# A change to a kernel

A Trainium2 kernel in raw Bass. Each change is traced through the code before it is run; then its result is given, and at the end why.

## The inputs

From the reference program:

~~~python
kernel_name = 'mk_vit_tower_cls_d1_tok_img512_r4_04ffef'
~~~

The reference program's inputs, by name, type and shape:

~~~text
x: float32 [64, 2, 104, 104]
cls_tok: float32 [1, 1, 128]
L0_tok_gamma: float32 [10, 104, 104]
L0_tok_beta: float32 [10, 104, 104]
L0_tok_W: float32 [128, 10, 8, 8]
L0_tok_b: float32 [128]
L0_attn_x_mark_enc: float32 [32, 128, 4]
L0_attn_x_dec: float32 [32, 64, 128]
L0_attn_x_mark_dec: float32 [32, 64, 4]
L0_attn_edge_index: int32 [2, 1024]
L0_attn_W1: float32 [1, 4]
L0_attn_b1: float32 [4]
L0_attn_W2: float32 [4, 4]
L0_attn_b2: float32 [4]
L0_attn_Wp: float32 [128, 640]
L0_attn_bp: float32 [128]
L0_ffn_ln_g: float32 [128]
L0_ffn_ln_b: float32 [128]
L0_ffn_Wq: float32 [128, 128]
L0_ffn_Wk: float32 [128, 128]
L0_ffn_Wv: float32 [128, 128]
L0_ffn_Wo: float32 [128, 128]
L0_ffn_qn_g: float32 [64]
L0_ffn_kn_g: float32 [64]
L0_ffn_gate_W: float32 [128, 8]
L0_ffn_gate_b: float32 [8]
L0_ffn_W1: float32 [8, 128, 512]
L0_ffn_b1: float32 [8, 512]
L0_ffn_W2: float32 [8, 512, 128]
L0_ffn_b2: float32 [8, 128]
~~~

## The kernel

This version passes the check below. Parts that the changes do not touch are left out, as marked.

~~~python
from contextlib import ExitStack
import concourse.bass as bass
from concourse import mybir
F32 = mybir.dt.float32
F16 = mybir.dt.float16
I32 = mybir.dt.int32
ALU = mybir.AluOpType
ACT = mybir.ActivationFunctionType
AX = mybir.AxisListType
B, C, S = 64, 2, 104
HP, PATCH = 4, 8
NP = S // PATCH
# ... lines 13 to 15 left out
D = 128
TOK = NP * NP + 1
NB = 4
G = B // NB
T = NB * TOK
TH = T // 2
QC = TOK // 2
TILES = T // QC
H, DH = 2, 64
E, FF = 8, 512
CH = FF // D
SLOTS = E * CH
LAG = 2
EPS_TOK, EPS_LN, EPS_L2 = 1e-7, 1e-5, 1e-12
EDGES = 1024
# ... lines 31 to 36 stand in the diff
CELLS = NG1 * NG1
R1, R0 = 4, 3
COL_B1, COL_TB, COL_BP, COL_LNG, COL_LNB, COL_CLS, COL_QN, COL_KN = 0, 32, 33, 34, 35, 36, 37, 38
PACK_A = {"gamma": SHIFTS * NP * NP, "conv_w": SHIFTS * D}
PACK_B = {"beta": SHIFTS * NP * NP, "cols": 39, "scal": 28, "wp": 5 * D, "wv_t": D, "wo": D, "wq": D,
          "wk": D, "gate_w": E, "gate_b": E, "b2": D}
def vit_tower(nc, cells1, cells0, pack_a, pack_b, edge, w1, w2, out):
    with ExitStack() as ctx:
        def sb(name, shape, dt=F32):
            return ctx.enter_context(nc.sbuf_tensor(name, shape, dt))
        def sem(name):
            return ctx.enter_context(nc.semaphore(name))
        bank = [ctx.enter_context(nc.psum_tensor(f"pair{i}", [128, 2, 512], F32)) for i in range(4)]
        hid_ps = bank[0:2]
        eo_ps = bank[2]
        fr_ps = bank[3]
        def flat(pair):
            return pair[:, :, :].rearrange("p b n -> p (b n)")
        def halves(ps):
            return ps[:, :, 0:TH]
        def two(ap):
            return ap.rearrange("p (b n) -> p b n", b=2)
# ... lines 59 to 71 left out
        gate_ws, gate_bs, b2_s = packs["gate_w"], packs["gate_b"][0:QC, :], packs["b2"][0:E, :]
        area = sb("area", [128, AREA])
        stage_all = sb("stage_sb", [128, NST * FF])
        stage = [stage_all[:, i * FF:(i + 1) * FF] for i in range(NST)]
        ident = sb("ident", [128, 128])
        ident16 = sb("ident16", [128, 128], F16)
        mean_m = sb("mean_m", [128, 128])
        count_m = sb("count_m", [128, 128])
        head_m = sb("head_m", [128, 128])
        mask = sb("mask", [QC, QC], mybir.dt.bfloat16)
        identb = sb("identb", [QC, QC], mybir.dt.bfloat16)
        conv_u = sb("conv_u", [128, NP * NP])
        conv_b = sb("conv_b", [128, NP * NP])
        adj_t = sb("adj_t", [128, 128])
# ... lines 86 to 92 stand in the diff
        edge_f = sb("edge_f", [128, 2 * EK])
        deg = sb("deg", [128, 4])
        stat = sb("stat", [128, 8 * B])
        img = sb("img", [128, 2 * B])
        rq = sb("rq", [QC, NB * 4])
        qn = sb("qn", [QC, NB * 4])
        mx = sb("mx", [QC, NB * 4])
        nbias = sb("nbias", [QC, NB * 4])
# ... lines 101 to 104 left out
        gts = sb("gts", [QC, TILES * E])
        gm = sb("gm", [QC, TILES * 2])
        gt_t = sb("gt_t", [E, T])
        gate_dram = nc.dram_tensor("gate_scratch", (E, T), F32, kind="Internal").ap()
        at = [0]
        def take(n, whole=area):
            at[0] += n
            return whole[:, at[0] - n:at[0]]
        N1, N0 = NG1 * B, NP * B
        row1 = [take(N1) for _ in range(R1)]
        row0 = [take(N0) for _ in range(R0)]
        sq1 = [take(N1) for _ in range(2)]
        sq0 = [take(N0) for _ in range(2)]
        ax1, as1, ax0, as0 = take(N1), take(N1), take(N0), take(N0)
        xg = [[take(N0) for _ in range(SHIFTS)] for _ in range(2)]
        assert at[0] <= AREA
        at[0] = 0
        oh = take(2 * EK * D // 2, stage_all).bitcast(F16)
# ... lines 123 to 138 stand in the diff
        yh, yl = take(T // 2).bitcast(F16), take(T // 2).bitcast(F16)
        assert at[0] <= AREA, at[0]
        consts_ready, pack_a_in, pack_b_in, edge_in = map(sem, ("consts_ready", "pack_a_in", "pack_b_in", "edge_in"))
        row1_in = [sem(f"row1_in{k}") for k in range(R1)]
        row0_in = [sem(f"row0_in{k}") for k in range(R0)]
        xsum_done, xsq_done, sqsum1_done, sqsum0_done = map(
            sem, ("xsum_done", "xsq_done", "sqsum1_done", "sqsum0_done"))
        fix_step, fixed = map(sem, ("fix_step", "fixed"))
        wstage_in, whi_done, wlo_done = map(sem, ("wstage_in", "whi_done", "wlo_done"))
        pe_prep, act_prep, dve_prep, pool_prep = map(sem, ("pe_prep", "act_prep", "dve_prep", "pool_prep"))
# ... lines 149 to 161 stand in the diff
        yh_ready, yl_ready = map(sem, ("yh_ready", "yl_ready"))
        logit_ps, lg_step, lge_ready, gate_step = map(sem, ("logit_ps", "lg_step", "lge_ready", "gate_step"))
        gt_ps, gt_ready, gate_out = map(sem, ("gt_ps", "gt_ready", "gate_out"))
        gate_in = [sem(f"gate_in{n}") for n in range(2)]
# ... lines 166 to 172 stand in the diff
            return two(ht[:, bass.ds(g * T, T)])
        SCORE = H * 3 * QC
        def score_at(h, c):
            return h * 3 * QC + c * QC, (c + 1) * QC
        def score_ps_at(b):
            return hid_ps[b // 2][0:QC, :, (b % 2) * 3 * QC:(b % 2 + 1) * 3 * QC]
# ... lines 179 to 184 left out
        def _(sp):
# ... lines 186 to 210 left out
            def gates(g, later=True):
                sp.wait_ge(gt_ready, g + 1)
                sp.dma_start(gate_dram, gt_t[:, :]).then_inc(gate_out, 16)
                sp.wait_ge(gate_out, 16 * (g + 1))
                if later:
                    sp.wait_ge(tmp_ready, g * E)
                for n in range(2):
                    e0, e1 = n * (E // 2), (n + 1) * (E // 2)
                    sp.dma_start(gbc[:, e0 * T:e1 * T], gate_dram[e0:e1, :].rearrange("e t -> (e t)")
                                 .partition_broadcast(128)).then_inc(gate_in[n], 16)
# ... lines 221 to 230 left out
        def _(pool):
# ... lines 232 to 299 left out
        def _(act):
            act.dma_start(edge_i[:, :], edge).then_inc(edge_in, 16)
            act.dma_start(packs["pack_b"][:, :], pack_b).then_inc(pack_b_in, 16)
            def prep_evac():
                act.wait_ge(pe_prep, 1)
                nc.scalar.activation(conv_u[:, :], hid_ps[0][:, 0, 0:NP * NP], ACT.Copy).then_inc(act_prep, 1)
                nc.scalar.activation(conv_b[:, :], hid_ps[0][:, 1, 0:NP * NP], ACT.Identity,
                                     bias=col(COL_TB)).then_inc(act_prep, 1)
                act.wait_ge(dve_prep, 1)
                nc.scalar.activation(deg[:, 1:2], deg[:, 0:1], ACT.Sqrt).then_inc(act_prep, 1)
                act.wait_ge(pe_prep, 4)
                nc.scalar.activation(adj, eo_ps[:, 0, 0:128], ACT.Copy).then_inc(act_prep, 1)
                act.wait_ge(pe_prep, 6)
                nc.scalar.activation(gcn_c[:, :], eo_ps[:, 0, 128:129], ACT.Identity,
                                     bias=col(COL_BP)).then_inc(act_prep, 1)
# ... lines 315 to 321 stand in the diff
                    act.wait_ge(sqsum1_done, a - 1)
                nc.scalar.activation(sq1[a % 2], row1[a % R1], ACT.Square).then_inc(xsq_done, 1)
            def squares0(p):
                act.wait_ge(row0_in[p % R0], 16 * (p // R0 + 1))
                if p >= 2:
                    act.wait_ge(sqsum0_done, p - 1)
                nc.scalar.activation(sq0[p % 2], row0[p % R0], ACT.Square).then_inc(xsq_done, 1)
# ... lines 329 to 341 left out
            tokens_out(NP - 1)
            act.wait_ge(pack_b_in, 16)
            nc.scalar.activation(ht[:, :].rearrange("p (b t) -> p t b", t=TOK)[:, 0, :],
                                 col(COL_CLS).broadcast_to([128, B]), ACT.Copy).then_inc(tok_done, 1)
            act.wait_ge(stat_step, 14)
            nc.scalar.activation(stat[:, 5 * B:6 * B], stat[:, 4 * B:5 * B], ACT.Sqrt, bias=eps[:, 0:1]).then_inc(act_stat, 1)
            for i in range(2 * E):
                act.wait_ge(wstage_in, 16 * (i + 1))
# ... lines 350 to 393 stand in the diff
                    for h in range(H):
                        n = 4 * b + 2 * c + h
                        o0, w = score_at(h, c)
                        nc.scalar.activation(probs[:, b * SCORE + o0:b * SCORE + o0 + w],
# ... lines 398 to 414 stand in the diff
                n = g * SLOTS + slot
                act.wait_ge(hid_ps_ready, n + 1)
                if slot >= 2:
                    act.wait_ge(hlo_ready, n - 1)
                nc.scalar.activation(two(hid[slot % 2]), halves(hid_ps[slot % 2]), ACT.Gelu_apprx_tanh,
                                     bias=col(COL_B1 + slot)).then_inc(hid_ready, 1)
                if slot % 2:
                    if slot >= 3:
# ... lines 423 to 436 stand in the diff
        def _(pe):
            mm, tr = nc.tensor.matmul, nc.tensor.transpose
            pe.wait_ge(consts_ready, 1)
            pe.wait_ge(pack_a_in, 16)
            pe.wait_ge(pack_b_in, 16)
            def prepare():
                for n, src in enumerate((gam, beta)):
                    for s in range(SHIFTS):
                        last = mm(hid_ps[0][:, n, 0:NP * NP], conv_w[:, s * D:(s + 1) * D],
# ... lines 446 to 461 left out
                for h in range(H):
                    last = mm(eo_ps[:, 1, 0:D] if h == 0 else hid_ps[0][:, 0, 0:D], wv_t[h * DH:(h + 1) * DH, :],
# ... lines 464 to 468 left out
                for h in range(H):
                    last = mm(eo_ps[:, 0, 2 * D + 2:2 * D + 3], wvo[:, h * D:(h + 1) * D], col(COL_LNB),
                              start=(h == 0), stop=(h == H - 1))
                last.then_inc(pe_prep, 1)
            def conv(p):
# ... lines 474 to 476 left out
                for s in range(SHIFTS):
                    for a, b in ((0, 512), (512, N0)):
                        last = mm(flat(fr_ps)[:, a:b], conv_w[:, s * D:(s + 1) * D], xg[p % 2][s][:, a:b],
# ... lines 480 to 486 left out
            mm(hid_ps[0][:, 0, 0:2 * B], count_m[:, :], stat[:, 0:2 * B], start=True, stop=True).then_inc(pe_stat, 1)
            pe.wait_ge(tok_done, NP + 1)
            pe.wait_ge(wlo_done, 2 * E)
            def both(lhs, rhs, start=True, stop=True):
# ... lines 491 to 550 stand in the diff
                    for c in range(2):
                        w = (c + 1) * QC
                        mm(ps[:, h, c * QC:c * QC + w], qs[p, (2 * b + c) * QC:(2 * b + c + 1) * QC],
                           kb[p, b * TOK:b * TOK + w], start=True, stop=False)
                        last = mm(ps[:, h, c * QC + w - QC:c * QC + w], identb[:, :], mask[:, :], start=False, stop=True)
                last.then_inc(score_ps, 1)
            def turn_probs(g, b, later):
                pe.wait_ge(p_ready, g * NB + b + 1)
                if b >= 2:
                    pe.wait_ge(pt_ready, g * NB + b - 1)
                elif later:
                    pe.wait_ge(tmp_ready, g * E)
                for n in range(3 * H):
                    last = tr(eo_ps[0:QC, b % 2, n * QC:(n + 1) * QC],
                              probs[:, b * SCORE + n * QC:b * SCORE + (n + 1) * QC], ident[0:QC, 0:QC])
# ... lines 566 to 612 stand in the diff
                    pe.wait_ge(yl_ready, g + 1)
                elif slot >= 2 and slot % 2 == 0:
                    pe.wait_ge(hid_ready, n - 1)
                elif slot >= 2:
                    pe.wait_ge(hhi_act, g * (SLOTS // 2) + (slot - 1) // 2)
                w = slice(slot * D, (slot + 1) * D)
                for i, (lhs, rhs) in enumerate(((w1h, yh), (w1h, yl), (w1l, yh))):
                    for j in range(2):
                        last = mm(hid_ps[slot % 2][:, j, 0:TH], lhs[:, w], rhs[:, j * TH:(j + 1) * TH],
                                  start=(i == 0), stop=(i == 2))
                last.then_inc(hid_ps_ready, 1)
            def experts_out(g, m):
                n = g * SLOTS + m
                pe.wait_ge(hlo_ready, n + 1)
                if m and m % CH == 0:
                    pe.wait_ge(tmp_ready, g * E + m // CH)
                w = slice(m * D, (m + 1) * D)
                for i, (lhs, rhs) in enumerate(((w2h, hh[m % 3]), (w2h, hl[m % 3]), (w2l, hh[m % 3]))):
                    for j in range(2):
# ... lines 632 to 651 stand in the diff
        def _(dve):
            v = nc.vector
            def prepare():
                dve.wait_ge(pe_prep, 2)
                v.tensor_reduce(deg[:, 0:1], hid_ps[1][:, 0, 0:D], AX.X, ALU.add).then_inc(dve_prep, 1)
                dve.wait_ge(act_prep, 3)
                v.reciprocal(deg[:, 2:3], deg[:, 1:2]).then_inc(dve_prep, 1)
                dve.wait_ge(dve_prep, 2)
# ... lines 660 to 685 left out
            for p in range(NP):
# ... lines 687 to 693 left out
                for s, (src, c0) in enumerate(((row0[p % R0], 0), (lower, 0), (lower, 1), (upper, 0), (upper, 1))):
                    gv = gam_v[:, s, p, :].unsqueeze(2).broadcast_to([128, NP, B])
                    last = v.tensor_tensor(xg[p % 2][s].rearrange("p (j b) -> p j b", b=B),
# ... lines 697 to 727 left out
            v.reciprocal(img[:, 0:B], stat[:, 5 * B:6 * B]).then_inc(stat_step, 1)
            dve.wait_ge(stat_step, 15)
            v.scalar_tensor_tensor(img[:, B:2 * B], stat[:, 2 * B:3 * B], -1.0, img[:, 0:B],
                                   ALU.mult, ALU.mult).then_inc(stat_step, 1)
            dve.wait_ge(stat_step, 16)
# ... lines 733 to 740 stand in the diff
                                               ALU.mult, ALU.add).then_inc(fix_step, 1)
                    for b in range(NB):
                        dve.wait_ge(fix_step, NB * g + (b + 1))
                        h_b = ht[:, bass.ds(g * T + (b * TOK + 1), NP * NP)]
# ... lines 745 to 778 stand in the diff
                ps = hid_ps[m][0:QC, :, 0:2 * 3 * QC].rearrange("p h (i n) -> p i h n", i=2)
                for c in range(2):
                    v.tensor_reduce(mx4[:, c], ps[:, :, :, c * QC:(2 * c + 1) * QC],
                                    AX.X, ALU.max).then_inc(max_ready, 1)
                dve.wait_ge(max_ready, 2 * (g * (NB // 2) + m + 1))
                v.scalar_tensor_tensor(nbias[:, 8 * m:8 * m + 8], mx[:, 8 * m:8 * m + 8], -1.0,
                                       rq[:, 8 * m:8 * m + 8], ALU.mult, ALU.mult).then_inc(nb_ready, 1)
            def normalise(g, b):
# ... lines 787 to 789 left out
                for c in range(2):
                    for h in range(H):
                        o0, w = score_at(h, c)
                        p = probs[:, b * SCORE + o0:b * SCORE + o0 + w]
                        n = 4 * b + 2 * c + h
                        last = v.tensor_scalar(p, p, rs[:, n:n + 1], None, ALU.mult)
                last.then_inc(p_ready, 1)
            def turned(g, b):
                dve.wait_ge(pt_ps, g * NB + b + 1)
# ... lines 799 to 815 stand in the diff
                v.tensor_tensor(yl, y32, yh, ALU.subtract).then_inc(yl_ready, 1)
                dve.wait_ge(logit_ps, g + 1)
                lg3 = lg[:, :].rearrange("p (t e) -> p t e", e=E)
                v.tensor_tensor(lg3, eo_ps[0:QC, 0, 0:TILES * E].rearrange("p (t e) -> p t e", e=E),
                                gate_bs.unsqueeze(1).broadcast_to([QC, TILES, E]), ALU.add).then_inc(lg_step, 1)
                dve.wait_ge(lg_step, 3 * g + 1)
                v.tensor_reduce(gm[:, 0:TILES], lg3, AX.X, ALU.max).then_inc(lg_step, 1)
# ... lines 823 to 828 stand in the diff
                dve.wait_ge(gate_step, 3 * g + 1)
                v.reciprocal(gm[:, 0:TILES], gm[:, TILES:2 * TILES]).then_inc(gate_step, 1)
                dve.wait_ge(gate_step, 3 * g + 2)
# ... lines 832 to 845 stand in the diff
                if slot >= 3:
                    dve.wait_ge(chunk_used, n - 2)
                if slot % 2:
                    dve.wait_ge(hhi_act, g * (SLOTS // 2) + (slot + 1) // 2)
                else:
                    v.tensor_copy(hh[slot % 3], hid[slot % 2]).then_inc(hhi_dve, 1)
                    dve.wait_ge(hhi_dve, g * (SLOTS // 2) + slot // 2 + 1)
                v.tensor_tensor(hl[slot % 3], hid[slot % 2], hh[slot % 3], ALU.subtract).then_inc(hlo_ready, 1)
            def weigh(g, e):
                dve.wait_ge(chunk_used, g * SLOTS + (e + 1) * CH)
                dve.wait_ge(gate_in[e // (E // 2)], 16 * (g + 1))
                if e >= 2:
                    dve.wait_ge(acc_step, g * E + e - 1)
                v.tensor_tensor(two(tmp[e % 2]), halves(eo_ps), two(gbc[:, e * T:(e + 1) * T]),
                                ALU.mult).then_inc(tmp_ready, 1)
            def expert_slot(g, slot):
                if slot < SLOTS:
# ... lines 863 to 879 stand in the diff
    from concourse.bass_utils import run_bass_kernel_spmd
    def a(name):
        return np.asarray(inputs[name])
    def pack(layout, parts):
        for name, n in layout.items():
            assert parts[name].shape == (128, n), name
# ... lines 886 to 917 left out
~~~

## The check

Each version is built for the chip and then run in the instruction-level simulator with its race detector on. The run must end, and the outputs must be finite and agree with the reference within bounds. A version can fail by a data race, a semaphore race, a deadlock, NaN or inf, wrong values, a read of memory that it has not written, or a refusal by the build. The simulator fills memory that was never written with NaN and refuses most reads of bytes that still belong to an earlier tile.

## Change 1, to the kernel above

~~~diff
--- before.py
+++ after.py
@@ -31,6 +31,9 @@
 EK = EDGES // 128
 NST = 4
 AREA = 22444
+QK_SLOTS = {7: "q", 10: "k", 29: "sums"}
+EARLY_SLOTS = {4: "fix", 13: "mean", 14: "dev", 15: "sq"}
+GATE_SLOTS = {2: "turn", 4: "bias"}
 MASKED = -1e30
 COUNT = C * SHIFTS * S * S
 KP = C * PATCH * PATCH
@@ -86,7 +89,7 @@
         gcn_m = sb("gcn_m", [128, 4 * D])
         gcn_c = sb("gcn_c", [128, 1])
         wvo = sb("wvo", [128, H * D])
-        att_b = sb("att_b", [128, 3])
+        att_b = sb("att_b", [128, 4])
         gq = sb("gq", [128, 2])
         eps = sb("eps", [128, 4])
         edge_i = sb("edge_i", [128, 2 * EK], I32)
@@ -123,16 +126,16 @@
         iota_f, adj_n, adj = (take(D, stage_all) for _ in range(3))
         assert at[0] <= NST * FF
         at[0] = 0
-        dev, sq, std = take(T), take(T), take(T)
-        probs = area[0:QC, 0:NB * 6 * QC]
-        h1 = take(4 * T)
-        vp = h1[0:QC, 0:NB * 512]
-        rst, xh, qs, kb, sqq = (take(T) for _ in range(5))
-        fix = sqq[:, 0:NB * NP * NP]
+        dev, sq, h1 = take(T), take(T), take(4 * T)
+        sqk, fix = h1[:, 0:T], h1[:, T:T + NB * NP * NP]
+        rst, krst, xh, qs, kb, sqq = (take(T) for _ in range(6))
         hid = [take(T) for _ in range(2)]
         hh = [take(T // 2).bitcast(F16) for _ in range(3)]
         hl = [take(T // 2).bitcast(F16) for _ in range(3)]
         gbc = take(E * T)
+        vp = gbc[0:QC, 0:NB * 512]
+        probs = gbc[0:QC, NB * 512:NB * (512 + 6 * QC)]
+        assert NB * (512 + 6 * QC) <= (E - 1) * T
         tmp = [take(T) for _ in range(2)]
         pt = [take(6 * QC) for _ in range(2)]
         y32, acc = take(T), take(T)
@@ -149,13 +152,13 @@
         stat_step, act_stat, pe_stat, mul_done = map(sem, ("stat_step", "act_stat", "pe_stat", "mul_done"))
         conv_done, tok_done = map(sem, ("conv_done", "tok_done"))
         mean_ps, dev_ready, sq_ready, var_ps = map(sem, ("mean_ps", "dev_ready", "sq_ready", "var_ps"))
-        std_ready, rst_ready, xh_ready = map(sem, ("std_ready", "rst_ready", "xh_ready"))
+        ln1_ready, rst_ready, xh_ready = map(sem, ("ln1_ready", "rst_ready", "xh_ready"))
         g_ps, h1_ready, gcn_ps, h2_ready = map(sem, ("g_ps", "h1_ready", "gcn_ps", "h2_ready"))
         mean2_ps, dev2_ready, sq2_ready, var2_ps = map(sem, ("mean2_ps", "dev2_ready", "sq2_ready", "var2_ps"))
-        std2_ready, rst2_ready, hx_ready = map(sem, ("std2_ready", "rst2_ready", "hx_ready"))
+        ln2_ready, rst2_ready, hx_ready = map(sem, ("ln2_ready", "rst2_ready", "hx_ready"))
         q_ps, q_ready, k_ps, k_ready = map(sem, ("q_ps", "q_ready", "k_ps", "k_ready"))
-        ss_ready, ss_ps, ssd_ready = map(sem, ("ss_ready", "ss_ps", "ssd_ready"))
-        krst_ready, qk_ready = map(sem, ("krst_ready", "qk_ready"))
+        ss_ready, ss_ps, ssln_ready = map(sem, ("ss_ready", "ss_ps", "ssln_ready"))
+        krst_ready, kn_ready = map(sem, ("krst_ready", "kn_ready"))
         vp_ps, vp_ready, score_ps, max_ready = map(sem, ("vp_ps", "vp_ready", "score_ps", "max_ready"))
         nb_ready, exp_ready, rs_ready, p_ready = map(sem, ("nb_ready", "exp_ready", "rs_ready", "p_ready"))
         pt_ps, pt_ready, pv_ps, y_ready = map(sem, ("pt_ps", "pt_ready", "pv_ps", "y_ready"))
@@ -166,7 +169,7 @@
         hid_ps_ready, hid_ready, hhi_act, hhi_dve = map(sem, ("hid_ps_ready", "hid_ready", "hhi_act", "hhi_dve"))
         hlo_ready, chunk_used, tmp_ready, acc_step = map(sem, ("hlo_ready", "chunk_used", "tmp_ready", "acc_step"))
         b2_ps, acc_init, out_done = map(sem, ("b2_ps", "acc_init", "out_done"))
-        PREP_PE, PREP_ACT, PREP_POOL, PREP_DVE = 8, 8, 15 + 1 + 2 * EK, 22
+        PREP_PE, PREP_ACT, PREP_POOL, PREP_DVE = 8, 9, 15 + 1 + 2 * EK, 22
         def col(n):
             return cols[:, n:n + 1]
         def tokens(g):
@@ -315,7 +318,10 @@
                 nc.scalar.activation(wvo[:, 0:D], eo_ps[:, 1, 0:D], ACT.Copy).then_inc(act_prep, 1)
                 nc.scalar.activation(wvo[:, D:2 * D], hid_ps[0][:, 0, 0:D], ACT.Copy).then_inc(act_prep, 1)
                 act.wait_ge(pe_prep, 8)
-                nc.scalar.activation(att_b[:, :], eo_ps[:, 0, 256:259], ACT.Copy).then_inc(act_prep, 1)
+                nc.scalar.activation(att_b[:, 0:3], eo_ps[:, 0, 256:259], ACT.Copy).then_inc(act_prep, 1)
+                act.wait_ge(dve_prep, PREP_DVE)
+                nc.scalar.activation(att_b[:, 3:4], eo_ps[:, 0, 256:257], ACT.Identity,
+                                     scale=gq[:, 1:2]).then_inc(act_prep, 1)
             def squares1(a):
                 act.wait_ge(row1_in[a % R1], 16 * (a // R1 + 1))
                 if a >= 2:
@@ -350,44 +356,54 @@
                 hi = w1h if i < E else w2h
                 j = i % E
                 nc.scalar.activation(hi[:, j * FF:(j + 1) * FF], stage[i % NST], ACT.Copy).then_inc(whi_done, 1)
-            def front(g, slot):
-                if slot == 2:
+            def early(g, step):
+                if step == "sq":
                     act.wait_ge(dev_ready, g + 1)
                     nc.scalar.activation(sq, dev, ACT.Square).then_inc(sq_ready, 1)
-                if slot == 4:
+            def graph(g, step):
+                if step == "ln1":
                     act.wait_ge(var_ps, g + 1)
-                    nc.scalar.activation(two(std), halves(fr_ps), ACT.Sqrt, bias=eps[:, 1:2]).then_inc(std_ready, 1)
-                if slot in (7, 8):
+                    nc.scalar.activation(two(rst), halves(fr_ps), ACT.Ln, bias=eps[:, 1:2]).then_inc(ln1_ready, 1)
+                    act.wait_ge(ln1_ready, g + 1)
+                    nc.scalar.activation(rst, rst, ACT.Exp, scale=-0.5).then_inc(rst_ready, 1)
+                if step == "relu":
                     act.wait_ge(g_ps, g + 1)
-                    for c in (0, 1) if slot == 7 else (2, 3):
+                    for c in range(4):
                         nc.scalar.activation(two(h1[:, c * T:(c + 1) * T]), halves(fr_ps), ACT.Relu,
                                              bias=scal[:, 4 + c:5 + c], scale=scal[:, c:c + 1]).then_inc(h1_ready, 1)
-                if slot == 16:
+                if step == "sq2":
                     act.wait_ge(dev2_ready, g + 1)
                     nc.scalar.activation(sq, dev, ACT.Square).then_inc(sq2_ready, 1)
-                if slot == 18:
+                if step == "ln2":
                     act.wait_ge(var2_ps, g + 1)
-                    nc.scalar.activation(two(std), halves(fr_ps), ACT.Sqrt, bias=eps[:, 2:3],
-                                         scale=1.0 + EPS_LN).then_inc(std2_ready, 1)
-                if slot == 21:
+                    nc.scalar.activation(two(rst), halves(fr_ps), ACT.Ln, bias=eps[:, 2:3],
+                                         scale=1.0 + EPS_LN).then_inc(ln2_ready, 1)
+                    act.wait_ge(ln2_ready, g + 1)
+                    nc.scalar.activation(rst, rst, ACT.Exp, scale=-0.5).then_inc(rst2_ready, 1)
+            def queries_keys(g, step):
+                if step == "q":
                     act.wait_ge(q_ps, g + 1)
-                    nc.scalar.activation(two(qs), halves(fr_ps), ACT.Identity, bias=att_b[:, 0:1]).then_inc(q_ready, 1)
-                if slot == 23:
+                    nc.scalar.activation(two(sqq), halves(fr_ps), ACT.Square, bias=att_b[:, 0:1]).then_inc(ss_ready, 1)
+                    nc.scalar.activation(two(qs), halves(fr_ps), ACT.Identity, bias=att_b[:, 3:4],
+                                         scale=gq[:, 1:2]).then_inc(q_ready, 1)
+                if step == "k":
                     act.wait_ge(k_ps, g + 1)
+                    nc.scalar.activation(two(sqk), halves(fr_ps), ACT.Square, bias=att_b[:, 1:2]).then_inc(ss_ready, 1)
                     nc.scalar.activation(two(kb), halves(fr_ps), ACT.Identity, bias=att_b[:, 1:2]).then_inc(k_ready, 1)
-                if slot == 24:
-                    act.wait_ge(q_ready, g + 1)
-                    nc.scalar.activation(sqq, qs, ACT.Square).then_inc(ss_ready, 1)
-                    act.wait_ge(k_ready, g + 1)
-                    nc.scalar.activation(sq, kb, ACT.Square).then_inc(ss_ready, 1)
-                if slot == 26:
+                if step == "norms":
                     act.wait_ge(ss_ps, g + 1)
-                    nc.scalar.activation(two(std), halves(fr_ps), ACT.Sqrt, bias=eps[:, 3:4]).then_inc(ssd_ready, 1)
-                    nc.scalar.activation(qn[:, :], fr_ps[0:QC, 0, TH:TH + NB * 4], ACT.Sqrt,
-                                         bias=eps[0:QC, 3:4]).then_inc(ssd_ready, 1)
-            def values_evac(g, b):
+                    nc.scalar.activation(two(krst), halves(fr_ps), ACT.Ln, bias=eps[:, 3:4]).then_inc(ssln_ready, 1)
+                    nc.scalar.activation(qn[:, :], fr_ps[0:QC, 0, TH:TH + NB * 4], ACT.Ln,
+                                         bias=eps[0:QC, 3:4]).then_inc(ssln_ready, 1)
+                    act.wait_ge(ssln_ready, 2 * (g + 1))
+                    nc.scalar.activation(krst, krst, ACT.Exp, scale=-0.5).then_inc(krst_ready, 1)
+                    nc.scalar.activation(rq[:, :], qn[:, :], ACT.Exp, scale=-0.5).then_inc(krst_ready, 1)
+            def values_evac(g, b, later):
                 act.wait_ge(vp_ps, g * NB + b + 1)
-                nc.scalar.activation(vp[:, b * 512:(b + 1) * 512], fr_ps[0:QC, b % 2, :], ACT.Copy).then_inc(vp_ready, 1)
+                if b == 0 and later:
+                    act.wait_ge(tmp_ready, g * E - 1)
+                nc.scalar.activation(vp[:, b * 512:(b + 1) * 512], hid_ps[b // 2][0:QC, b % 2, :],
+                                     ACT.Copy).then_inc(vp_ready, 1)
             def exps(g, b):
                 act.wait_ge(nb_ready, g * (NB // 2) + b // 2 + 1)
                 for c in range(2):
@@ -398,17 +414,26 @@
                                              score_ps_at(b)[:, h, c * QC:c * QC + w], ACT.Exp,
                                              bias=nbias[:, n:n + 1], scale=rq[:, n:n + 1],
                                              accum_out=sm[:, n:n + 1]).then_inc(exp_ready, 1)
-            def attention(g):
-                values_evac(g, 0)
-                values_evac(g, 1)
+            def attention(g, later, ahead):
+                queries_keys(g, "norms")
+                values_evac(g, 0, later)
+                values_evac(g, 1, later)
+                if ahead:
+                    graph(g + 1, "ln1")
+                values_evac(g, 2, later)
+                values_evac(g, 3, later)
                 exps(g, 0)
                 exps(g, 1)
-                values_evac(g, 2)
-                values_evac(g, 3)
+                if ahead:
+                    graph(g + 1, "relu")
                 exps(g, 2)
                 exps(g, 3)
+                if ahead:
+                    graph(g + 1, "sq2")
                 act.wait_ge(pv_ps, NB * (g + 1))
-                nc.scalar.activation(two(y32), halves(fr_ps), ACT.Identity, bias=att_b[:, 2:3]).then_inc(y_ready, 1)
+                nc.scalar.activation(two(y32), halves(hid_ps[0]), ACT.Identity, bias=att_b[:, 2:3]).then_inc(y_ready, 1)
+                if ahead:
+                    graph(g + 1, "ln2")
                 act.wait_ge(lg_step, 3 * (g + 1))
                 nc.scalar.activation(lge[:, :], lg[:, :], ACT.Exp).then_inc(lge_ready, 1)
             def experts(g, slot):
@@ -423,14 +448,25 @@
                         act.wait_ge(chunk_used, n - 2)
                     nc.scalar.activation(two(hh[slot % 3]), halves(hid_ps[slot % 2]), ACT.Gelu_apprx_tanh,
                                          bias=col(COL_B1 + slot)).then_inc(hhi_act, 1)
-            for slot in range(SLOTS):
-                front(0, slot)
-            attention(0)
-            with act.Fori(1, G) as g:
+            def ffn(g, ahead):
                 for slot in range(SLOTS):
-                    experts(g - 1, slot)
-                    front(g, slot)
-                attention(g)
+                    experts(g, slot)
+                    if slot in QK_SLOTS:
+                        queries_keys(g + 1, QK_SLOTS[slot])
+                    if ahead and slot in EARLY_SLOTS:
+                        early(g + 2, EARLY_SLOTS[slot])
+            early(0, "sq")
+            for step in ("ln1", "relu", "sq2", "ln2"):
+                graph(0, step)
+            queries_keys(0, "q")
+            queries_keys(0, "k")
+            early(1, "sq")
+            attention(0, False, True)
+            with act.Fori(1, G - 1) as g:
+                ffn(g - 1, True)
+                attention(g, True, True)
+            ffn(G - 2, False)
+            attention(G - 1, True, False)
             for slot in range(SLOTS):
                 experts(G - 1, slot)
         @block.tensor
@@ -491,60 +527,66 @@
                 for j in range(2):
                     last = mm(fr_ps[:, j, 0:TH], lhs, rhs[:, j, :], start=start, stop=stop)
                 return last
-            def front(g, slot, first=False):
-                if slot == 1:
+            def early(g, step, later=True):
+                if step == "mean":
                     pe.wait_ge(fixed, g + 1)
-                    if not first:
-                        pe.wait_ge(acc_init, g)
+                    if later:
+                        pe.wait_ge(k_ready, g)
                     both(mean_m[:, :], tokens(g)).then_inc(mean_ps, 1)
-                if slot == 3:
+            def graph(g, step):
+                if step == "var":
                     pe.wait_ge(sq_ready, g + 1)
                     both(mean_m[:, :], two(sq)).then_inc(var_ps, 1)
-                if slot == 6:
+                if step == "edges":
                     pe.wait_ge(xh_ready, g + 1)
                     both(adj_t[:, :], two(xh)).then_inc(g_ps, 1)
-                if slot == 9:
+                if step == "plain":
                     pe.wait_ge(h1_ready, 4 * (g + 1))
                     both(wp_t[:, 0:D], two(xh), stop=False)
-                if 10 <= slot < 14:
-                    c = slot - 10
-                    last = both(gcn_m[:, c * D:(c + 1) * D], two(h1[:, c * T:(c + 1) * T]),
-                                start=False, stop=(c == 3))
-                    if c == 3:
+                if step in range(4):
+                    last = both(gcn_m[:, step * D:(step + 1) * D], two(h1[:, step * T:(step + 1) * T]),
+                                start=False, stop=(step == 3))
+                    if step == 3:
                         last.then_inc(gcn_ps, 1)
-                if slot == 15:
+                if step == "mean2":
                     pe.wait_ge(h2_ready, g + 1)
                     both(mean_m[:, :], tokens(g)).then_inc(mean2_ps, 1)
-                if slot == 17:
+                if step == "var2":
                     pe.wait_ge(sq2_ready, g + 1)
                     both(mean_m[:, :], two(sq)).then_inc(var2_ps, 1)
-                if slot == 20:
+            def queries_keys(g, step, later=True, ahead=True):
+                if step == "q":
                     pe.wait_ge(hx_ready, g + 1)
+                    if later:
+                        pe.wait_ge(acc_init, g)
                     both(wq_s, two(xh)).then_inc(q_ps, 1)
-                if slot == 22:
+                if step == "k":
                     pe.wait_ge(q_ready, g + 1)
                     both(wk_s, two(xh)).then_inc(k_ps, 1)
-                if slot == 25:
+                if step == "sums":
                     pe.wait_ge(k_ready, g + 1)
                     pe.wait_ge(ss_ready, 2 * (g + 1))
-                    both(head_m[:, :], two(sq))
+                    if ahead:
+                        pe.wait_ge(dev_ready, g + 2)
+                    both(head_m[:, :], two(sqk))
                     for t in range(TILES):
                         last = mm(fr_ps[0:QC, 0, TH + 2 * t:TH + 2 * t + 2], sqq[:, t * QC:(t + 1) * QC],
                                   head_m[:, 0:DH + 1:DH], start=True, stop=True)
                     last.then_inc(ss_ps, 1)
-            def values(g, b):
-                if b < 2:
-                    pe.wait_ge(ssd_ready, 2 * (g + 1))
-                else:
-                    pe.wait_ge(vp_ready, g * NB + b - 1)
+            def values(g, b, later):
+                if b == 0 and later:
+                    pe.wait_ge(hid_ready, g * SLOTS - 1)
+                if b == 2 and later:
+                    pe.wait_ge(hhi_act, g * (SLOTS // 2))
                 for k in range(2):
                     t = 2 * b + k
-                    last = mm(fr_ps[0:QC, b % 2, k * H * D:(k + 1) * H * D], xh[:, t * QC:(t + 1) * QC], wvo[:, :],
-                              start=True, stop=True)
+                    last = mm(hid_ps[b // 2][0:QC, b % 2, k * H * D:(k + 1) * H * D], xh[:, t * QC:(t + 1) * QC],
+                              wvo[:, :], start=True, stop=True)
                 last.then_inc(vp_ps, 1)
             def scores(g, b):
                 if b == 0:
-                    pe.wait_ge(qk_ready, 2 * (g + 1))
+                    pe.wait_ge(kn_ready, g + 1)
+                pe.wait_ge(vp_ready, g * NB + 2 * (b // 2) + 2)
                 ps = score_ps_at(b)
                 for h in range(H):
                     p = slice(h * DH, (h + 1) * DH)
@@ -566,47 +608,64 @@
                 last.then_inc(pt_ps, 1)
             def weigh(g, b):
                 pe.wait_ge(pt_ready, g * NB + b + 1)
-                if b == 0:
-                    pe.wait_ge(vp_ready, NB * (g + 1))
                 for k in range(2):
                     for h in range(H):
                         v0 = b * 512 + k * H * D + h * D
                         p0 = h * 3 * QC + k * TOK
                         y0 = (b % 2) * TOK
-                        last = mm(fr_ps[:, b // 2, y0 + k * QC:y0 + TOK], vp[:, v0:v0 + D],
+                        last = mm(hid_ps[0][:, b // 2, y0 + k * QC:y0 + TOK], vp[:, v0:v0 + D],
                                   pt[b % 2][0:QC, p0:p0 + TOK - k * QC],
                                   start=(k == 0 and h == 0), stop=(k == 1 and h == H - 1))
                 last.then_inc(pv_ps, 1)
-            def attention(g, later):
-                values(g, 0)
-                values(g, 1)
+            def gates(g, step):
+                if step == "turn":
+                    pe.wait_ge(gate_step, 3 * (g + 1))
+                    for t in range(TILES):
+                        b, m = t // NB, t % NB
+                        last = tr(fr_ps[0:E, b, m * QC:(m + 1) * QC], gts[:, t * E:(t + 1) * E], ident[0:QC, 0:QC])
+                    last.then_inc(gt_ps, 1)
+                if step == "bias":
+                    pe.wait_ge(gt_ready, g + 1)
+                    both(b2_s, two(gt_t[:, :])).then_inc(b2_ps, 1)
+            def attention(g, later, ahead):
+                if not later:
+                    values(g, 0, later)
+                    values(g, 1, later)
+                values(g, 2, later)
+                values(g, 3, later)
+                if ahead:
+                    pe.wait_ge(ssln_ready, 2 * (g + 1))
+                    graph(g + 1, "var")
                 scores(g, 0)
                 scores(g, 1)
                 scores(g, 2)
                 scores(g, 3)
-                values(g, 2)
-                values(g, 3)
+                if ahead:
+                    graph(g + 1, "edges")
                 turn_probs(g, 0, later)
                 turn_probs(g, 1, later)
+                if ahead:
+                    graph(g + 1, "plain")
                 weigh(g, 0)
+                weigh(g, 1)
+                if ahead:
+                    graph(g + 1, 0)
+                    graph(g + 1, 1)
                 turn_probs(g, 2, later)
-                weigh(g, 1)
                 turn_probs(g, 3, later)
+                if ahead:
+                    graph(g + 1, 2)
+                    graph(g + 1, 3)
                 weigh(g, 2)
                 weigh(g, 3)
+                if ahead:
+                    graph(g + 1, "mean2")
                 pe.wait_ge(y_ready, g + 1)
                 pe.wait_ge(pt_ready, NB * (g + 1))
                 for t in range(TILES):
                     last = mm(eo_ps[0:QC, 0, t * E:(t + 1) * E], y32[:, t * QC:(t + 1) * QC], gate_ws,
                               start=True, stop=True)
                 last.then_inc(logit_ps, 1)
-                pe.wait_ge(gate_step, 3 * (g + 1))
-                for t in range(TILES):
-                    b, m = t // NB, t % NB
-                    last = tr(eo_ps[0:E, b, D + m * QC:D + (m + 1) * QC], gts[:, t * E:(t + 1) * E], ident[0:QC, 0:QC])
-                last.then_inc(gt_ps, 1)
-                pe.wait_ge(gt_ready, g + 1)
-                both(b2_s, two(gt_t[:, :])).then_inc(b2_ps, 1)
             def experts_in(g, slot):
                 n = g * SLOTS + slot
                 if slot == 0:
@@ -632,20 +691,40 @@
                         last = mm(eo_ps[:, j, 0:TH], lhs[:, w], rhs[:, j * TH:(j + 1) * TH],
                                   start=(m % CH == 0 and i == 0), stop=(m % CH == CH - 1 and i == 2))
                 last.then_inc(chunk_used, 1)
-            for slot in range(SLOTS):
-                front(0, slot, first=True)
-            attention(0, False)
-            with pe.Fori(1, G) as g:
+            def ffn(g, ahead):
                 for slot in range(SLOTS + LAG):
                     if slot < SLOTS:
-                        experts_in(g - 1, slot)
-                        front(g, slot)
+                        experts_in(g, slot)
+                        if slot == 0 and ahead:
+                            graph(g + 1, "var2")
+                        if slot in GATE_SLOTS:
+                            gates(g, GATE_SLOTS[slot])
+                        if slot in QK_SLOTS:
+                            queries_keys(g + 1, QK_SLOTS[slot], ahead=ahead)
+                        if ahead and slot in EARLY_SLOTS:
+                            early(g + 2, EARLY_SLOTS[slot])
+                    else:
+                        values(g + 1, slot - SLOTS, True)
                     if slot >= LAG:
-                        experts_out(g - 1, slot - LAG)
-                attention(g, True)
+                        experts_out(g, slot - LAG)
+            early(0, "mean", later=False)
+            for step in ("var", "edges", "plain", 0, 1, 2, 3, "mean2", "var2"):
+                graph(0, step)
+            queries_keys(0, "q", later=False)
+            queries_keys(0, "k")
+            early(1, "mean")
+            queries_keys(0, "sums")
+            attention(0, False, True)
+            with pe.Fori(1, G - 1) as g:
+                ffn(g - 1, True)
+                attention(g, True, True)
+            ffn(G - 2, False)
+            attention(G - 1, True, False)
             for slot in range(SLOTS + LAG):
                 if slot < SLOTS:
                     experts_in(G - 1, slot)
+                    if slot in GATE_SLOTS:
+                        gates(G - 1, GATE_SLOTS[slot])
                 if slot >= LAG:
                     experts_out(G - 1, slot - LAG)
         @block.vector
@@ -733,8 +812,8 @@
             dve.wait_ge(act_prep, PREP_ACT)
             dve.wait_ge(tok_done, NP + 1)
             dve.wait_ge(conv_done, NP)
-            def front(g, slot):
-                if slot == 0:
+            def early(g, step):
+                if step == "fix":
                     for b in range(NB):
                         v.scalar_tensor_tensor(fix[:, b * NP * NP:(b + 1) * NP * NP], conv_u[:, :],
                                                img[:, bass.ds(g * NB + (B + b), 1)], conv_b[:, :],
@@ -745,34 +824,27 @@
                         last = v.scalar_tensor_tensor(h_b, h_b, img[:, bass.ds(g * NB + b, 1)],
                                                       fix[:, b * NP * NP:(b + 1) * NP * NP], ALU.mult, ALU.add)
                     last.then_inc(fixed, 1)
-                if slot == 1:
+                if step == "dev":
                     dve.wait_ge(mean_ps, g + 1)
                     v.tensor_tensor(two(dev), tokens(g), halves(fr_ps), ALU.subtract).then_inc(dev_ready, 1)
-                if slot == 5:
-                    dve.wait_ge(std_ready, g + 1)
-                    v.reciprocal(rst, std).then_inc(rst_ready, 1)
+            def graph(g, step):
+                if step == "xh":
                     dve.wait_ge(rst_ready, g + 1)
                     v.tensor_tensor(xh, dev, rst, ALU.mult).then_inc(xh_ready, 1)
-                if slot == 14:
+                if step == "h2":
                     dve.wait_ge(gcn_ps, g + 1)
                     v.scalar_tensor_tensor(tokens(g), halves(fr_ps), gcn_c[:, 0:1], tokens(g),
                                            ALU.add, ALU.add).then_inc(h2_ready, 1)
-                if slot == 15:
+                if step == "dev2":
                     dve.wait_ge(mean2_ps, g + 1)
                     dve.wait_ge(h2_ready, g + 1)
                     v.tensor_tensor(two(dev), tokens(g), halves(fr_ps), ALU.subtract).then_inc(dev2_ready, 1)
-                if slot == 19:
-                    dve.wait_ge(std2_ready, g + 1)
-                    v.reciprocal(rst, std).then_inc(rst2_ready, 1)
+                if step == "hx":
                     dve.wait_ge(rst2_ready, g + 1)
                     v.scalar_tensor_tensor(xh, dev, col(COL_LNG), rst, ALU.mult, ALU.mult).then_inc(hx_ready, 1)
-                if slot == 27:
-                    dve.wait_ge(ssd_ready, 2 * (g + 1))
-                    v.reciprocal(rst, std).then_inc(krst_ready, 1)
-                    v.reciprocal(rq[:, :], qn[:, :]).then_inc(krst_ready, 1)
-                    dve.wait_ge(krst_ready, 2 * (g + 1))
-                    v.tensor_tensor(kb, kb, rst, ALU.mult).then_inc(qk_ready, 1)
-                    v.tensor_scalar(qs, qs, gq[:, 1:2], None, ALU.mult).then_inc(qk_ready, 1)
+            def keys_norm(g):
+                dve.wait_ge(krst_ready, 2 * (g + 1))
+                v.tensor_tensor(kb, kb, krst, ALU.mult).then_inc(kn_ready, 1)
             def maxima(g, m):
                 dve.wait_ge(score_ps, (g * (NB // 2) + m + 1) * 2)
                 mx4 = mx[:, 8 * m:8 * m + 8].rearrange("p (i c h) -> p c i h", c=2, h=H)
@@ -799,17 +871,25 @@
                 if b >= 2:
                     dve.wait_ge(pv_ps, g * NB + b - 1)
                 v.tensor_copy(pt[b % 2][0:QC, :], eo_ps[0:QC, b % 2, 0:SCORE]).then_inc(pt_ready, 1)
-            def attention(g, later):
+            def attention(g, later, ahead):
+                keys_norm(g)
+                if ahead:
+                    dve.wait_ge(vp_ps, NB * (g + 1))
+                    graph(g + 1, "xh")
                 maxima(g, 0)
                 maxima(g, 1)
                 normalise(g, 0)
                 normalise(g, 1)
                 turned(g, 0)
+                turned(g, 1)
                 normalise(g, 2)
-                turned(g, 1)
                 normalise(g, 3)
+                if ahead:
+                    graph(g + 1, "h2")
                 turned(g, 2)
                 turned(g, 3)
+                if ahead:
+                    graph(g + 1, "dev2")
                 dve.wait_ge(y_ready, g + 1)
                 v.tensor_copy(yh, y32).then_inc(yh_ready, 1)
                 dve.wait_ge(yh_ready, g + 1)
@@ -823,6 +903,8 @@
                 dve.wait_ge(lg_step, 3 * g + 2)
                 v.tensor_tensor(lg3, lg3, gm[:, 0:TILES].unsqueeze(2).broadcast_to([QC, TILES, E]),
                                 ALU.subtract).then_inc(lg_step, 1)
+                if ahead:
+                    graph(g + 1, "hx")
                 dve.wait_ge(lge_ready, g + 1)
                 lge3 = lge[:, :].rearrange("p (t e) -> p t e", e=E)
                 v.tensor_reduce(gm[:, TILES:2 * TILES], lge3, AX.X, ALU.add).then_inc(gate_step, 1)
@@ -832,14 +914,17 @@
                 v.tensor_tensor(gts[:, :].rearrange("p (t e) -> p t e", e=E), lge3,
                                 gm[:, 0:TILES].unsqueeze(2).broadcast_to([QC, TILES, E]),
                                 ALU.mult).then_inc(gate_step, 1)
-                dve.wait_ge(gt_ps, g + 1)
-                if later:
-                    dve.wait_ge(gate_out, 16 * g)
-                v.tensor_copy(two(gt_t[:, :]), eo_ps[0:E, :, D:D + TH]).then_inc(gt_ready, 1)
-                dve.wait_ge(b2_ps, g + 1)
-                if later:
-                    dve.wait_ge(out_done, 16 * g)
-                v.tensor_tensor(two(acc), halves(fr_ps), tokens(g), ALU.add).then_inc(acc_init, 1)
+            def gates(g, step, later):
+                if step == "turn":
+                    dve.wait_ge(gt_ps, g + 1)
+                    if later:
+                        dve.wait_ge(gate_out, 16 * g)
+                    v.tensor_copy(two(gt_t[:, :]), halves(fr_ps)[0:E]).then_inc(gt_ready, 1)
+                if step == "bias":
+                    dve.wait_ge(b2_ps, g + 1)
+                    if later:
+                        dve.wait_ge(out_done, 16 * g)
+                    v.tensor_tensor(two(acc), halves(fr_ps), tokens(g), ALU.add).then_inc(acc_init, 1)
             def experts(g, slot):
                 n = g * SLOTS + slot
                 dve.wait_ge(hid_ready, n + 1)
@@ -863,17 +948,28 @@
                     experts(g, slot)
                 if slot >= LAG and (slot - LAG) % CH == CH - 1:
                     weigh(g, (slot - LAG) // CH)
-            for slot in range(SLOTS):
-                front(0, slot)
-            attention(0, False)
-            with dve.Fori(1, G) as g:
+            def ffn(g, ahead, later=True):
                 for slot in range(SLOTS + LAG):
-                    expert_slot(g - 1, slot)
-                    if slot < SLOTS:
-                        front(g, slot)
-                attention(g, True)
-            for slot in range(SLOTS + LAG):
-                expert_slot(G - 1, slot)
+                    expert_slot(g, slot)
+                    if slot in GATE_SLOTS:
+                        gates(g, GATE_SLOTS[slot], later)
+                    if ahead and slot in EARLY_SLOTS:
+                        early(g + 2, EARLY_SLOTS[slot])
+            early(0, "fix")
+            early(0, "dev")
+            for step in ("xh", "h2", "dev2", "hx"):
+                graph(0, step)
+            early(1, "fix")
+            early(1, "dev")
+            attention(0, False, True)
+            ffn(0, True, later=False)
+            attention(1, True, True)
+            with dve.Fori(2, G - 1) as g:
+                ffn(g - 1, True)
+                attention(g, True, True)
+            ffn(G - 2, False)
+            attention(G - 1, True, False)
+            ffn(G - 1, False)
 def kernel(**inputs):
     import numpy as np
     import concourse.bacc as bacc
~~~

### Trace

1. The hunks in order.
- Constants: `QK_SLOTS`, `EARLY_SLOTS`, `GATE_SLOTS`.
- `att_b` widens to 4 columns.
- Area: `std` goes, `krst` comes, `sqk` and `fix` alias `h1`, and `vp` and `probs` alias `gbc`.
- Semaphores: `ln1_ready`, `ln2_ready`, `ssln_ready`, `kn_ready` replace older names, and PREP_ACT becomes 9.
- `prep_evac`: a scaled fourth `att_b` column.
- ACT: `front` splits into `early`, `graph`, `queries_keys`; Sqrt becomes Ln then Exp; values leave through `hid_ps`; attention interleaves `graph(g + 1, ...)`.
- PE: the same split; gate transposes and bias move to `fr_ps` inside the FFN; `ffn(g, ahead)` is new; the loop is `Fori(1, G - 1)` with a peeled tail.
- DVE: the same split; `keys_norm`, `gates`, and a loop from 2.

2. Space. T = 680. `dev, sq, h1` end at 4080, six tiles at 8160, `hid` at 9520, `hh` and `hl` at 11560, `gbc` at 17000, `tmp` at 18360, `pt` at 19380, `y32, acc` at 20740, `yh, yl` at 21420. That is below 22444. The new assert compares 4088 with 4760 and holds.

3. Does `vp`/`probs` inside `gbc` collide with the gate weights? They cover columns 0 to 4087, that is experts 0 to 6. `act.wait_ge(tmp_ready, g * E - 1)` means weighs 0 to 6 of group g-1 have read their parts before `vp` is written, and ACT writes `probs` later on its own queue. The gate DMA into `gbc` waits for `gt_ready`, which follows `gt_ps`, issued by PE after every read of `vp` and `probs`. The Trainium skill's TensorE page says matmuls start and complete in program order, so this closes.

4. `att_b` column 3. ACT increments are conv_u 1, conv_b 2, Sqrt 3, adj 4, gcn_c 5, wvo 6 and 7, att_b 8, new 9, matching PREP_ACT. The rest of DVE's `prepare` is left out, so whether it waits on ACT later than count 8 is not visible. The operands (PSUM input, [128,1] scale) are legal for ScalarE.

5. Prologue on `fr_ps`. mean(0) is read by dev(0); var(0) waits `sq_ready` 1; edges(0) waits `xh_ready`, which follows ln1; plain waits `h1_ready` 4; mean2 waits `h2_ready`; var2(0) waits `sq2_ready` 1; q waits `hx_ready`; k waits `q_ready`; mean(1) waits `k_ready` 1; sums(0) waits `dev_ready` 2. Each overwrite has its reader waited for. `fix` in `h1[T:...]` is rewritten by DVE after h2 had waited for `gcn_ps`, so the matmul reads of `h1` are over.

6. attention(0). Does weigh(0) overwrite scores of b = 1 in `hid_ps[0]` while ACT still reads? PE has passed `turn_probs(g, 1)`, waiting for `p_ready` 2, which follows both exponentials. Closed. Is there a cycle around h2? PE gives turn 2, turn 3, then graph 2 and 3; DVE gives normalise 2 and 3, then h2, then turned 2. turn 3 needs `p_ready` 4 and `pt_ready` 2, both earlier on DVE, so `gcn_ps` arrives. No cycle.

7. Hand-over into the FFN, first trip. ACT, at the end of attention(0), runs `graph(g + 1, "ln2")`, which is `act.wait_ge(var2_ps, g + 1)` with the inner g = 1, so it needs 2. PE does not run var2(1) in attention; it stands in `ffn`: `if slot == 0 and ahead: graph(g + 1, "var2")`. In ffn(0, True) PE passes experts_in(0, 0), which needs `yl_ready` from DVE, available before DVE reaches hx. So var2(1) runs, `var2_ps` is 2, ln2 and Exp follow, and DVE's hx(1) passes. The first trip works.

8. Middle trip, g = 5. The PE body is ffn(4, True), giving var2(5), then attention(5, True, True), whose last graph step is mean2(6). ACT waits in that attention for var2_ps 7, which ffn(5, True) on the next trip gives. PSUM hand-overs in the body: values at slots 32 and 33 wait for `hid_ready` of slot 30, values 2 and 3 for all `hhi_act`; q waits for `acc_init`. These hold.

9. Last trips. Does the tail still supply var2 for group 15? G = 16, and `Fori(1, G - 1)` runs g = 1 to 14, the end being exclusive as the old `Fori(1, G)` with its tail at G - 1 shows. The calls with ahead True are ffn(0) to ffn(13), so var2 runs for groups 1 to 14. With var2(0) in the prologue, `var2_ps` reaches 15.

10. The trip g = 14 calls `attention(g, True, True)` on all three engines. ACT there runs `graph(15, "ln2")`: `act.wait_ge(var2_ps, 16)`. PE then reaches `ffn(G - 2, False)`, where slot 0 skips var2(15) because `ahead` is False. In this `ffn` the flag limits `early(g + 2, ...)`, yet var2 concerns group g + 1, which exists at g = 14. No other printed line issues var2: `attention(G - 1, True, False)` contains no graph step, and the final slots contain none.

11. Consequence. ACT stops at `var2_ps` 16 before its logits Exp. DVE, in attention(14), stops at `graph(15, "hx")`, `dve.wait_ge(rst2_ready, 16)`. PE goes on to slot 2 of ffn(14), where the gate turn waits for `gate_step` 45; DVE gives the last three only after hx. Each waits for another, and the missing increment sits in code never emitted.

12. Remaining places. The q step in ffn(14) would also need `hx_ready` 16, part of the same block. `sums` with ahead False properly skips `dev_ready` 17, since early(16) does not exist. The gate bias on `acc` waits for `out_done`, and the first weigh is at slot 5, after the bias at slot 4. DVE's peel of ffn(0) and attention(1) keeps the group numbers contiguous with ACT and PE.

13. Weighing. No earlier race or bad read appears in the printed lines; step 4 leaves one unseen point. The skipped var2(15) is certain on every schedule: count 15 against a wait for 16. The forecast is a hang near the end of the run, after attention of group 14.

Verdict before the run: it deadlocks (chance of passing: 3 in 100).

### Result

The version deadlocked.

~~~text
DeadlockException: Deadlock detected!
simulate(): machine quiescent with 47 timeline(s) still parked — deadlock:
  core 0 I-209: parked on SemWait { wait: SyncWait { sync_type: semaphore, id: 176, ant_name: Some("gt_ready"), wait_mode: sem_ge_reg, wait_value: None, wait_reg: Some("SP_tmp_206") }, receive_overhead_ns: 0 }
  core 0 I-2458: parked on SemWait { wait: SyncWait { sync_type: semaphore, id: 181, ant_name: Some("hid_ready"), wait_mode: sem_ge_imm, wait_value: Some(449), wait_reg: None }, receive_overhead_ns: 29 }
~~~

## Trying a fix

Steps 9 to 11 found it: `var2_ps` stops at 15 against 16. Printed `gt_ready` is SP's wait in `gates`. `hid_ready` 449 fits `experts_in(14, 2)`, n - 1 with n = 450, so PE likely parks just before the gate turn that step 11 names. ACT never starts `experts(14, 0)`.

~~~diff
--- before.py
+++ after.py
@@ -696,5 +696,5 @@
                     if slot < SLOTS:
                         experts_in(g, slot)
-                        if slot == 0 and ahead:
+                        if slot == 0:
                             graph(g + 1, "var2")
                         if slot in GATE_SLOTS:
~~~

Every PE `ffn` call has a next group, so var2 now runs for groups 1 to 15 and `var2_ps` reaches 16. `experts_in(14, 0)` needs only `yl_ready` 15, which DVE gives before hx, so no new cycle forms. The final slots do not call `ffn`, so no var2(16) appears. The steps without lookahead in group 15 now run for the first time and could expose another fault; their printed waits look complete. Chance of passing: 90 in 100.

The patched version passed the check.

The run confirms the cause: with var2(15) issued, all groups finish and the outputs agree (not run on a chip). The patch cures the fault by restoring a missing step; it adds no order to the other groups, gives up no part of the change, and no other printed place needs mending. The group 15 steps that the forecast named as a risk ran without a finding.

## Why change 1 failed

A step's guard has to match the group it serves. In PE's `ffn`, `ahead` means that group g + 2 exists, as `early(g + 2, ...)` needs, while var2 serves g + 1, which every `ffn` call has. The code sets this rule. Before the change both engines ran `front(g, slot)` over the same groups, var2 at slot 17 and its ACT reader at slot 18, with no flag. A chip would hang too: nothing else raises `var2_ps`, and the Trainium skill's debugging page lists unsatisfiable semaphore waits as a cause of hangs.

The trace in hindsight. Steps 9 and 10 decided it, and they hold. Step 11 is false on where PE stops: "PE goes on to slot 2 of ffn(14), where the gate turn waits for `gate_step` 45". `experts_in` comes first at slot 2, and its wait for `hid_ready` 449 already holds PE, since ACT never runs `experts(14, 0)`; the gate turn is not reached. Step 13's "after attention of group 14" holds for PE alone: ACT and DVE stop inside that attention, as step 11 says. Step 1 is inexact in "gate transposes and bias move to `fr_ps`": only the transposes change bank, since the bias already went through `both` into `fr_ps`; both steps do move into the FFN. Step 4 left open a left-out wait in DVE's `prepare`, and step 6 leaned on the left-out head of `normalise`. The patched version keeps both places and passed, which settles those doubts for the simulator.

To carry over. When a software-pipelined loop is peeled and one flag guards steps for both g + 1 and g + 2, count each semaphore's increments through the peeled call for every step and compare them with the last wait on the other engines.
